# A change to a kernel

A Trainium2 kernel in raw Bass. Each change is traced through the code before it is run; then its result is given, and at the end why.

## The inputs

From the reference program:

~~~python
kernel_name = 'mk_xattn_ffn_d1_seqx_r4_236a9b'
_drawn_inputs = setup_inputs
def setup_inputs(seed: int=0):
    np.random.seed(seed)
    _w = jnp.asarray
    def _rec_inputs():
        import jax
        import jax.numpy as jnp
        _rk = jax.random.key(seed)
        x = -0.0002928 + 1 * jax.random.normal(jax.random.fold_in(_rk, 1), (2, 1024, 256), jnp.float32)
        _lenS = 1024 - jax.random.randint(jax.random.fold_in(_rk, 7), (2,), 0, max(1, 1024 // 4) + 1, jnp.int32)
        _lenS2 = 154 - jax.random.randint(jax.random.fold_in(_rk, 8), (2,), 0, max(1, 154 // 4) + 1, jnp.int32)
        _ctx_1024P = jax.random.normal(jax.random.fold_in(_rk, 11), (2, 16, 256), jnp.float32)
        _ctx_1024c = jax.random.dirichlet(jax.random.fold_in(_rk, 511), 0.3 * jnp.ones((16,), jnp.float32), (2, 154))
        _ctx_1024t = jnp.einsum('bsk,bkd->bsd', _ctx_1024c, _ctx_1024P)
        _ctx_1024t = _ctx_1024t * jax.lax.rsqrt(jnp.mean(jnp.square(_ctx_1024t)) + 1e-12) * 0.953939
        ctx_1024 = 0.000227908 + 0.99994 * (_ctx_1024t + 0.3 * jax.random.normal(jax.random.fold_in(_rk, 611), (2, 154, 256), jnp.float32))
        return (x, ctx_1024)
    x, ctx_1024 = _rec_inputs()
    def _L0_xattn_setup():
        import jax, jax.numpy as jnp
        import numpy as np
        HEADS = 16
        key = jax.random.key(seed)
        ks = jax.random.split(key, 6)
        b, n, m, dim = (2, 512, 128, 256)
        s = dim ** (-0.5)
        return {'x': jax.random.normal(ks[0], (b, n, dim), jnp.float32), 'mem': jax.random.normal(ks[1], (b, m, dim), jnp.float32), 'Wq': jax.random.normal(ks[2], (dim, dim), jnp.float32) * s, 'Wkv': jax.random.normal(ks[3], (dim, 2 * dim), jnp.float32) * s, 'Wout': jax.random.normal(ks[4], (dim, dim), jnp.float32) * s, 'bout': jnp.zeros((dim,), jnp.float32)}
    _L0_xattn_all = _L0_xattn_setup()
    _L0_xattn_in = {k: v for k, v in _L0_xattn_all.items() if k in ('Wq', 'Wkv', 'Wout', 'bout')}
    del _L0_xattn_all
    def _L0_ffn_setup():
        import jax, jax.numpy as jnp
        import numpy as np
        key = jax.random.key(seed)
        k0, k1, k2, k3 = jax.random.split(key, 4)
        B, S, D, F, E = (8, 512, 256, 512, 8)
        x = jax.random.normal(k0, (B, S, D), dtype=jnp.float32)
        Wg = jax.random.normal(k1, (D, E), dtype=jnp.float32) * 0.02
        W1 = jax.random.normal(k2, (E, D, F), dtype=jnp.float32) * 0.02
        W2 = jax.random.normal(k3, (E, F, D), dtype=jnp.float32) * 0.02
        return {'x': x, 'Wg': Wg, 'W1': W1, 'W2': W2}
    _L0_ffn_all = _L0_ffn_setup()
    _L0_ffn_in = {k: v for k, v in _L0_ffn_all.items() if k in ('Wg', 'W1', 'W2')}
    del _L0_ffn_all
    return {'x': x, 'ctx_1024': ctx_1024, 'L0_xattn_Wq': _L0_xattn_in['Wq'], 'L0_xattn_Wkv': _L0_xattn_in['Wkv'], 'L0_xattn_Wout': _L0_xattn_in['Wout'], 'L0_xattn_bout': _L0_xattn_in['bout'], 'L0_ffn_Wg': _L0_ffn_in['Wg'], 'L0_ffn_W1': _L0_ffn_in['W1'], 'L0_ffn_W2': _L0_ffn_in['W2']}
def setup_inputs(seed=0):
    import zlib
    import numpy as np
    out = dict(_drawn_inputs(seed))
    spreads = {'L0_xattn_bout': (0.0, 0.1)}
    factors = {'L0_ffn_Wg': 4.095, 'L0_ffn_W1': 3.907, 'L0_ffn_W2': 3.83}
    for name, (base, spread) in spreads.items():
        noise = np.random.default_rng([zlib.crc32(name.encode()), seed]).standard_normal(out[name].shape)
        drawn = base * np.exp(spread * noise) if base else spread * noise
        out[name] = jnp.asarray(drawn.astype(out[name].dtype))
    for name, factor in factors.items():
        out[name] = (out[name] * factor).astype(out[name].dtype)
    return out
~~~

## The kernel

This version passes the check below. Parts that the changes do not touch are left out, as marked.

~~~python
from contextlib import ExitStack
import concourse.bass as bass
from concourse import mybir
F32 = mybir.dt.float32
BF16 = mybir.dt.bfloat16
I32 = mybir.dt.int32
U32 = mybir.dt.uint32
U16 = mybir.dt.uint16
ALU = mybir.AluOpType
ACT = mybir.ActivationFunctionType
AX = mybir.AxisListType
P = 128
NB = 2
S = 1024
M = 154
D = 256
KT = D // P
H = 16
HD = D // H
NG = 4
GH = H // NG
J = M + S
JT = -(-J // P)
JP = JT * P
QT = S // P
T = NB * S
TT = T // P
E = 8
# ... lines 29 to 31 left out
NS = (T + E * (P - 1)) // P + 1
# ... lines 33 to 42 left out
XRING = 6
NST = 3
NS = -(-NS // RING) * RING
NS_MOST = (T // P + E // 2) // RING * RING
NOWHERE = 1 << 20
KROWS = NPROD * HD
SROWS = KROWS + 2
VC = 32
# ... lines 51 to 56 left out
STEPS = []
# ... lines 58 to 64 left out
NSTEP = len(STEPS)
# ... lines 66 to 80 left out
        c0 = c
# ... lines 82 to 87 left out
LAST = NB * NG - 1
def xattn_ffn(nc, x, ctx, Wq, Wkv, Wout, bout, Wg, W1, W2, out, rows_d, qd, kd, sums_d, recs_d, force_shift=False):
    es = ExitStack()
    with es:
        def sb(name, shape, dt=F32):
# ... lines 93 to 99 stand in the diff
        VN = NB * JT * D
# ... lines 101 to 107 stand in the diff
        c0 = GH * QT * 3
        mrow = piece_f[:, c0:c0 + GH * QT].rearrange("p (h q) -> p h q", h=GH)
        c0 += GH * QT
        shift = piece_f[:, c0:c0 + GH * QT].bitcast(BF16).rearrange("p (q h c) -> p q h c", q=QT, h=GH)
        c0 += GH * QT
        shiftT = piece_f[0:2 * GH, c0:c0 + S // 2].bitcast(BF16)
        mid = sb("mid", [P, NB * NG * S])
        xcT = mid[:, 0:NB * KT * JP].rearrange("p (b k n) -> p b k n", b=NB, k=KT)
        pk = mid[:, 0:NB * KT * S].rearrange("p (b k n) -> p b k n", b=NB, k=KT)
        raw = mid[:, NB * KT * S:NB * KT * S + S]
        den = mid[:, NB * KT * S + S:NB * KT * S + 2 * S]
        xn2a = mid[:, NB * KT * S + 2 * S:NB * KT * S + 2 * S + QT * D].rearrange("p (t n) -> p t n", t=QT)
        c0 = NB * KT * JP
        bias = mid[:, c0:c0 + D]
# ... lines 122 to 127 stand in the diff
        flat_t = sb("pbuf", [P, TT * XW])
        flat = flat_t[:, :]
        pbuf = flat[:, 0:2 * GH * S].rearrange("p (a h n) -> p a h n", a=2, h=GH)
        xn = flat[:, 0:TT * D].rearrange("p (t n) -> p t n", t=TT)
        xn2b = flat[:, 0:QT * D].rearrange("p (t n) -> p t n", t=QT)
        ctx_sb = flat[:, TT * D:TT * D + NB * 2 * D].rearrange("p (b t n) -> p b t n", b=NB, t=2)
        WK0 = TT * D
        c0 = WK0 + NB * 2 * D
        wq_sb = flat[:, c0:c0 + KT * D].rearrange("p (k n) -> p k n", k=KT)
        c0 += KT * D
# ... lines 138 to 144 stand in the diff
        tri = sb("tri", [P, P], BF16)
        heads = sb("heads", [P, P])
        same_e = sb("same_e", [P, P], BF16)
        prev_e = sb("prev_e", [P, P], BF16)
        before = sb("before", [P, P], BF16)
# ... lines 150 to 155 left out
        stats = sb("stats", [P, TT, 6])
        mv = sb("mv", [P, TT, 2])
        ve = sb("ve", [P, TT])
        rstd = sb("rstd", [P, TT])
# ... lines 160 to 168 left out
        ps = es.enter_context(nc.psum_tensor("ps", [P, 4096], F32))
        def bank(i):
            return ps[:, 512 * i:512 * i + 512]
# ... lines 172 to 186 left out
        w2_small = sem("w2_small")
# ... lines 188 to 193 left out
        dve_step = sem("dve_step")
# ... lines 195 to 198 left out
        tr_done = sem("tr_done")
        proj_ready = sem("proj_ready")
# ... lines 201 to 215 left out
        exp_done = sem("exp_done")
# ... lines 217 to 227 left out
        scaled = sem("scaled")
# ... lines 229 to 231 left out
        on_done = sem("on_done")
        back_ready = sem("back_ready")
        back_done = sem("back_done")
        wo_ready = sem("wo_ready")
        x1_done = sem("x1_done")
        xn2s_done = sem("xn2s_done")
# ... lines 238 to 247 stand in the diff
        pt_ready = sem("pt_ready")
# ... lines 249 to 278 left out
        def jobs_of(b):
            q = [[("q", b, m, n0, 512) for n0 in range(0, S, 512)] for m in range(KT)]
            k = [[("k", b, m, a, z - a) for (a, z) in ((0, M), (M, M + 512), (M + 512, J))] for m in range(KT)]
            v = [("v", b, t) for t in range(0, JT, 2)]
            flip = [[("t", b, q4, c) for c in range(KT)] for q4 in range(2)]
            if b == 0:
# ... lines 285 to 292 stand in the diff
            return bank((jn - len(JOBS)) % NBK)
        def flipped(b, end):
            return b * (1 + 2 * KT) + 1 + (KT * (min(end - M - 1, S - 1) // 512 + 1) if end > M else 0)
        QK = [n for n, j in enumerate(JOBS) if j[0] in "qk"]
        TR = [n for n, j in enumerate(JOBS) if j[0] in "tc"]
        VJ = [n for n, j in enumerate(JOBS) if j[0] == "v"]
        PER_HALF = 5
        PER_B = PER_HALF * KT
# ... lines 301 to 317 left out
        xT_sb = [work(D) for _ in range(2)]
# ... lines 319 to 333 stand in the diff
        route = [[v_st[i][:, :, :, :].rearrange("p t h c -> p (t h c)"), 0] for i in range(2)]
        route.append([flat[:, 2 * QT * D:2 * QT * D + JT * GH * VC], 0])
        def rwork(i, n):
            buf, at = route[i]
# ... lines 338 to 360 left out
        r_max = rwork(1, TT)
# ... lines 362 to 400 left out
        same_s = sb("same_s", [P, P], BF16)
# ... lines 402 to 408 stand in the diff
        def _(sp):
            xr = x.rearrange("b (t p) d -> p (b t) d", p=P)
            n = TT // 4
            for i in range(4):
                sp.dma_start(xres[:, i * n:(i + 1) * n, :], xr[:, i * n:(i + 1) * n, :]).then_inc(x_in[i], 16)
# ... lines 414 to 422 stand in the diff
                             ones_b[0:SROWS - KROWS, None, :].broadcast_to([SROWS - KROWS, GH * JP // P, P])).then_inc(ones_rows, 16)
                sp.dma_start(q_st[i][KROWS:SROWS, :, :].rearrange("p h n -> p (h n)").rearrange("p (a n) -> p a n", n=P),
                             zeros_b[0:SROWS - KROWS, None, :].broadcast_to([SROWS - KROWS, GH * S // P, P])).then_inc(ones_rows, 16)
            def store_pieces(i0, i1):
                for i in range(i0, i1):
                    kind, b, m, n0, w = JOBS[QK[i]]
# ... lines 429 to 473 left out
            def spread(g):
# ... lines 475 to 480 left out
                for r in range(GH):
                    at = GH * HD * pa + HD * r
# ... lines 483 to 486 left out
            for g in range(2 * NG - 1):
# ... lines 488 to 501 left out
                elif g == 4:
                    second_weights(range(0, E_EARLY))
            sp.wait_ge(v_in, 2 * NG)
            second_weights(range(E_EARLY, E))
            rd = rows_d.rearrange("(t p) n -> p t n", p=P)
# ... lines 507 to 517 stand in the diff
            fl = sp.value_load(more[0:1, 0:1], min_val=0, max_val=1)
# ... lines 519 to 521 left out
        @blk.gpsimd
# ... lines 523 to 528 stand in the diff
                                    base=0, pattern=[[-1, P]], channel_multiplier=1).then_inc(ident_made, 1)
# ... lines 530 to 571 left out
            def scale(g):
                b, k, at = g // NG, g % NG // 2, GH * HD * (g % 2)
                pool.wait_ge(v_in, min(g + 3, 2 * NG))
                pool.wait_ge(packed, 16 * GH * (g + 1))
                pool.wait_ge(den_in, 16 * GH * (g + 1))
                nc.gpsimd.tensor_tensor(pk[at:at + GH * HD, b, k, :], pk[at:at + GH * HD, b, k, :], den[at:at + GH * HD, :],
                                        ALU.mult).then_inc(scaled, 1)
                pool.wait_ge(scaled, g + 1)
            for g in range(2 * NG - 1):
                if g + 2 < 2 * NG:
                    pool.wait_ge(pv_done, (g + 1) * NSTEP + 2)
                    load_v(g % 2, (g + 2) // NG, (g + 2) % NG // 2)
# ... lines 584 to 590 stand in the diff
                                        bounds_check=T - 1, oob_is_err=False).then_inc(xs_in[k % XRING], 16)
# ... lines 592 to 612 left out
        def _(act):
# ... lines 614 to 619 left out
            act.dma_start(ctx_sb[0:M - P, :, 1, :], ctx[:, P:M, :].rearrange("b p d -> p b d")).then_inc(ctx_in, 16)
# ... lines 621 to 623 left out
            def square(i):
                w = JOBS[QK[i]][4]
                act.wait_ge(hi_done, i + 1)
                if i >= NSQ:
# ... lines 628 to 634 stand in the diff
                if job[0] == "t":
                    q4, k = job[2], job[3]
                    nc.scalar.copy(xcT[:, b, k, M + 512 * q4:M + 512 * q4 + 512], bk).then_inc(tr_done, 1)
# ... lines 638 to 643 stand in the diff
                    nc.scalar.copy(v_all[:, b, job[2]:job[2] + 2, :], bk.rearrange("p (t n) -> p t n", t=2)).then_inc(vcopy_done, 1)
                else:
                    w, sl = job[4], nqk % NPIECES
                    if nqk >= NPIECES:
                        act.wait_ge(qk_out[sl], 16 * (nqk // NPIECES))
                    nc.scalar.copy(piece[:, sl, 0, 0:w], bk[:, 0:w]).then_inc(hi_done, 1)
# ... lines 650 to 674 left out
            def take_raw(n, half):
# ... lines 676 to 679 left out
                else:
                    act.wait_ge(pv_done, 2 * NG * NSTEP + 2)
                nc.scalar.copy(raw[:, 512 * half:512 * half + 512], o_ps[:, 512 * half:512 * half + 512]).then_inc(last_raw, 1)
            def take_back(n, half):
                act.wait_ge(back_ready, n + 1)
                nc.scalar.copy(pk[GH * HD:P, 1, 1, 512 * half:512 * half + 512],
                               bank(BACK[half])[GH * HD:P, :]).then_inc(back_done, 1)
            def root2(n, t, w):
                act.wait_ge(ve2_done, n + 1)
                nc.scalar.activation(rstd[:, t:t + w], ve[:, t:t + w], ACT.Sqrt).then_inc(sqrt2_done, 1)
# ... lines 690 to 723 stand in the diff
            act.sem_inc(fg_done, 2)
# ... lines 725 to 729 left out
                                     accum_out=cnt_a[:, 0:1]).then_inc(acnt_done, 1)
# ... lines 731 to 736 stand in the diff
            nc.scalar.activation(warm[:, 4:5], ones_b[0:1, 0:1], ACT.Gelu)
# ... lines 738 to 741 left out
            def ffn_w(k):
                e = act.value_load(r_texp[0:1, k:k + 1], min_val=0, max_val=E - 1)
                act.wait_ge(fh_ready, k + 1)
                nc.scalar.copy(w1c_sb[k % 2], w1_sb[:, bass.ds(e * (KT * F), KT * F)]).then_inc(fw_done, 1)
# ... lines 746 to 753 left out
            def tiles(k0, k1):
# ... lines 755 to 767 left out
        def _(pe):
            pe.sem_inc(exp_done, NST)
# ... lines 770 to 772 left out
            def free_bank(jn):
                if jn in VJ:
                    pe.wait_ge(vcopy_done, VJ.index(jn) + 1)
                elif jn in TR:
# ... lines 777 to 782 stand in the diff
                pe.wait_ge(flag_done, b + 1)
                return pe.value_load(flag[0:1, b:b + 1], min_val=0, max_val=1)
            for jn, job in enumerate(JOBS):
                b, bk = job[1], job_bank(jn)
                if jn == len(JOBS) - 1:
# ... lines 788 to 790 left out
                if job[0] == "t":
                    q4, k = job[2], job[3]
                    for i in range(4):
                        pe.wait_ge(xn_done, b * QT + 4 * q4 + i + 1)
                        last = nc.tensor.transpose(bk[:, i * P:(i + 1) * P],
                                                   xn[:, b * QT + 4 * q4 + i, k * P:(k + 1) * P], ident[:, :])
                elif job[0] == "c":
                    pe.wait_ge(ident_made, 2)
                    pe.wait_ge(ctx_in, 32)
                    for k in range(KT):
                        nc.tensor.transpose(bk[:, k * M:k * M + P], ctx_sb[:, b, 0, k * P:(k + 1) * P], ident[:, :])
                        last = nc.tensor.transpose(bk[:, k * M + P:k * M + M],
                                                   ctx_sb[0:M - P, b, 1, k * P:(k + 1) * P], ident[0:M - P, 0:M - P])
                elif job[0] == "v":
                    t = job[2]
                    pe.wait_ge(w_in, 32)
                    pe.wait_ge(pad_done, 1)
                    pe.wait_ge(tr_done, flipped(b, (t + 2) * P))
                    for i in range(2):
# ... lines 810 to 815 stand in the diff
                    for m in range(KT):
                        for c in range(2):
                            at = (c * KT + m) * P
                            last = nc.tensor.matmul(bk[0:1, at:at + P], bpeak[:, b, m, c:c + 1], heads[:, :], start=True, stop=True)
                else:
# ... lines 821 to 823 left out
                    pe.wait_ge(tr_done, flipped(b, c0 + w))
                    for k in range(KT):
                        w_ap = (wq_sb if job[0] == "q" else wkv_sb)[:, k, m * P:(m + 1) * P]
                        last = nc.tensor.matmul(bk[:, 0:w], w_ap, xcT[:, b, k, c0:c0 + w],
# ... lines 828 to 833 left out
            def scores(pa, s, r, g0):
                pe.wait_ge(exp_done, (g0 * NSTEP + s) * GH + r + 1)
                for (t, q0, c0) in STEPS[s]:
                    for (a, z) in split_at_bank(c0, c0 + S - q0):
                        for c in range(0, P, 32):
                            last = nc.tensor.matmul(st_ps[(s * GH + r) % NST][c:c + 32, a:z],
                                                    k_st[pa][:, r, t * P + c:t * P + c + 32],
                                                    q_st[pa][:, r, q0 + a - c0:q0 + z - c0], start=True, stop=True,
                                                    skip_group_check=True)
# ... lines 843 to 863 left out
            def maxima(pa, g0):
# ... lines 865 to 881 left out
                for qt in range(QT):
                    last = nc.tensor.transpose(bt[:, qt * P:(qt + 1) * P],
# ... lines 884 to 891 left out
            def group(pa, g0, fl, before_g=None):
# ... lines 893 to 895 left out
                for s in range(NSTEP):
# ... lines 897 to 899 left out
                    scores(pa, s, NST, g0)
                    values_before(1, pa, s, g0, before_g)
            for g in range(2 * NG):
                if g == 2 * KT:
                    fl = shifted(1)
# ... lines 905 to 938 stand in the diff
                    at = (4 * half + i) * P
                    last = nc.tensor.transpose(bank(4 + half)[:, i * P:(i + 1) * P], raw[:, at:at + P], ident[:, :])
                last.then_inc(flip_ready, 1)
            def back(n, half):
                pe.wait_ge(on_done, n + 1)
# ... lines 944 to 989 stand in the diff
            pe.wait_ge(probs_done, 1)
            nc.tensor.transpose(bank(0)[:, 0:P], r_probs, ident[:, :]).then_inc(pt_ready, 1)
            for i in range(ROUNDS):
                at = bank(1 + i % 2)[:, 0:3]
                nc.tensor.matmul(at, ones_b[:, :], offset_b[:, 0:3], start=True, stop=False, skip_group_check=True)
# ... lines 995 to 997 left out
                nc.tensor.matmul(at[:, 2:3], same_h[:, :], cnt_a[:, 0:1], start=False, stop=True,
                                 skip_group_check=True).then_inc(tot_ready, 1)
            at = bank(5)[:, 0:1]
# ... lines 1001 to 1077 left out
        def _(v):
            steps = [0]
            def seq(ins):
                steps[0] += 1
                ins.then_inc(dve_step, 1)
                v.wait_ge(dve_step, steps[0])
# ... lines 1084 to 1102 left out
            def scale_rows(tiles, src, dst, done):
                for t in tiles:
                    nc.vector.tensor_scalar(dst(t), src(t), mv[:, t, 0:1], rstd[:, t:t + 1],
                                            ALU.subtract, ALU.mult).then_inc(done, 1)
# ... lines 1107 to 1173 left out
            def bound(b):
                v.wait_ge(norm_done, PER_B * (b + 1))
                for m in range(KT):
                    o = b * PER_B + m * PER_HALF
                    for c, (a, z) in enumerate([(o, o + 2), (o + 2, o + PER_HALF)]):
                        nc.vector.reduce_max(bpeak[:, b, m, c:c + 1], n2[:, a:z], AX.X).then_inc(bound_done, 1)
            def set_flag(b):
                jn = JOBS.index(("n", b))
                v.wait_ge(proj_ready, jn + 1)
                limit = (SAFE / SCALE) ** 2 if not force_shift else -1.0
                seq(nc.vector.tensor_copy(bsum, job_bank(jn)[0:1, 0:KT * P]))
# ... lines 1185 to 1190 stand in the diff
                elif i == 1:
                    means_of(2)
                    stats_of(3)
                elif i == 3:
# ... lines 1195 to 1204 left out
                elif i == 7:
                    head_constants()
                elif i == PER_B - 1:
                    bound(0)
                    expert_constants()
# ... lines 1210 to 1216 stand in the diff
                if i >= NREM:
                    v.wait_ge(low_done, i - NREM + 1)
                nc.vector.tensor_tensor(rem[:, i % NREM, 0:w], job_bank(QK[i])[:, 0:w],
                                        piece[:, i % NPIECES, 0, 0:w], ALU.subtract).then_inc(lo_done, 1)
                v.wait_ge(sq_done, i + 1)
                nc.vector.reduce_max(n2[:, n2_col(i):n2_col(i) + 1], sq[:, i % NSQ, 0:w], AX.X).then_inc(norm_done, 1)
# ... lines 1223 to 1225 left out
            def take_maxima(pa, g0):
# ... lines 1227 to 1240 left out
                nc.vector.tensor_tensor(shift[:, :, :, 1].rearrange("p q h -> p h q"), mrow[:, :, :], hi,
                                        ALU.subtract).then_inc(sh_done[pa], 1)
# ... lines 1243 to 1249 left out
            def masks(g0):
                for s in range(1, NSTEP):
                    if g0 == 0 and s == NSTEP - 2:
# ... lines 1253 to 1259 stand in the diff
                        for (t, q0, c0) in STEPS[s]:
                            w = min(P, S - q0)
                            off = 0
                            if t == 1:
                                w, off = 2 * P - M, M - P
                            a = pbuf[:, s % 2, r, c0:c0 + w]
                            last = nc.vector.scalar_tensor_tensor(a, a, 3.0e38, seen[:, off:off + w], ALU.min, ALU.mult)
                        last.then_inc(mask_done, 1)
            def take_outputs(g0):
                v.wait_ge(biased, TT)
                v.wait_ge(pv_done, g0 * NSTEP + NSTEP + 2)
# ... lines 1271 to 1282 left out
            for g in range(2 * NG):
# ... lines 1284 to 1299 stand in the diff
                    nc.vector.bn_aggr(mv[:, t, :], stats[:, t, :]).then_inc(dve_step, 1)
                    steps[0] += 1
                v.wait_ge(dve_step, steps[0])
                nc.vector.tensor_scalar_add(ve[:, t0:t0 + w], mv[:, t0:t0 + w, 1], EPS).then_inc(ve2_done, 1)
            def refine2(n, t0, n_t, shifted):
                a, w = rstd[:, t0:t0 + n_t], nt1[:, t0:t0 + n_t]
                v.wait_ge(sqrt2_done, n + 1)
                seq(nc.vector.reciprocal(a, a))
                seq(nc.vector.tensor_tensor(w, a, a, ALU.mult))
                seq(nc.vector.tensor_tensor(w, w, ve[:, t0:t0 + n_t], ALU.mult))
                seq(nc.vector.tensor_scalar(w, w, -0.5, 1.5, ALU.mult, ALU.add))
                seq(nc.vector.tensor_tensor(a, a, w, ALU.mult))
                if shifted:
                    nc.vector.scalar_tensor_tensor(shift2[:, t0:t0 + n_t], mv[:, t0:t0 + n_t, 0], -1.0, a,
                                                   ALU.mult, ALU.mult).then_inc(refined, 1)
            def divide(n, half):
                v.wait_ge(flip_ready, n + 1)
                src = bank(4 + half).rearrange("p (g c) -> p g c", c=VC)
# ... lines 1318 to 1345 stand in the diff
            seq(nc.vector.memset(r_one, 1.0))
# ... lines 1347 to 1349 left out
            seq(nc.vector.memset(r_ind[:, 0:TT], 0.0))
# ... lines 1351 to 1361 stand in the diff
            nc.vector.scalar_tensor_tensor(pr, pr, 0.5, r_max[:, :, None].broadcast_to([P, TT, E]),
                                           ALU.mult, ALU.mult).then_inc(probs_done, 1)
# ... lines 1364 to 1369 left out
            for half, shifts in enumerate(SHIFTS):
# ... lines 1371 to 1374 left out
                for n, w in enumerate(STEPS_OF[half]):
                    for j in range(1, 3):
                        last = nc.vector.tensor_scalar(r_junk[j], r_key[half], c[:, j:j + 1], 0.0, ALU.is_ge, ALU.add,
# ... lines 1378 to 1512 left out
~~~

## The check

Each version is built for the chip and then run in the instruction-level simulator with its race detector on. The run must end, and the outputs must be finite and agree with the reference within bounds. A version can fail by a data race, a semaphore race, a deadlock, NaN or inf, wrong values, a read of memory that it has not written, or a refusal by the build. The simulator fills memory that was never written with NaN and refuses most reads of bytes that still belong to an earlier tile.

## Change 1, to the kernel above

~~~diff
--- before.py
+++ after.py
@@ -93,7 +93,9 @@
             return es.enter_context(nc.sbuf_tensor(name, shape, dt))
         def sem(name):
             return es.enter_context(nc.semaphore(name))
-        xres = sb("xres", [P, TT, D])
+        xe = sb("xe", [P, TT, D + E])
+        xres = xe[:, :, 0:D]
+        lx = xe[:, :, D:]
         wts = sb("wts", [P, E * KT * F + E * FT * D])
         w1_sb = wts[:, 0:E * KT * F]
         w2_sb = wts[:, E * KT * F:]
@@ -101,7 +103,7 @@
         v_all = wts[:, E * KT * F + E * FT * D - VN:].rearrange("p (b t n) -> p b t n", b=NB, t=JT)
         E_EARLY = (E * FT * D - VN) // (FT * D)
         piece = w1_sb[:, 0:NPIECES * 3 * 512 // 2].bitcast(BF16).rearrange("p (a c n) -> p a c n", a=NPIECES, c=3)
-        piece_f = sb("piece_f", [P, 2304])
+        piece_f = sb("piece_f", [P, 2048])
         sq = piece_f[:, 0:NSQ * 256].bitcast(BF16).rearrange("p (a n) -> p a n", a=NSQ)
         bsum = piece_f[0:1, NSQ * 256:NSQ * 256 + KT * P]
         mx = piece_f[:, 0:GH * QT * 3].rearrange("p (h q j) -> p h q j", h=GH, q=QT)
@@ -122,6 +124,19 @@
         c0 += D
         icol = mid[:, c0:c0 + P].bitcast(I32)
         ic2 = mid[:, c0 + P:c0 + 2 * P].bitcast(I32)
+        c0 += 2 * P
+        mean_f = mid[:, c0:c0 + P]
+        c0 += P
+        woT = mid[:, c0:c0 + KT * D].rearrange("p (k n) -> p k n", k=KT)
+        c0 += KT * D
+        lxT = mid[:, c0:c0 + S // 2]
+        c0 += S // 2
+        wgc = mid[:, c0:c0 + KT * 32].rearrange("p (k e) -> p k e", k=KT)
+        c0 += KT * 32
+        bout_c = mid[:, c0:c0 + KT]
+        c0 += KT
+        bw = mid[:, c0:c0 + E]
+        std1 = mid[:, c0 + E:c0 + E + TT]
         q_st = [sb(f"q_st{i}", [SROWS, GH, S], BF16) for i in range(2)]
         k_st = [sb(f"k_st{i}", [SROWS, GH, JP], BF16) for i in range(2)]
         v_st = [sb(f"v_st{i}", [P, JT, GH, VC]) for i in range(2)]
@@ -138,7 +153,7 @@
         wkv_sb = flat[:, c0:c0 + KT * 2 * D].rearrange("p (k n) -> p k n", k=KT)
         c0 += KT * 2 * D
         rem = flat[:, c0:c0 + NREM * 512].rearrange("p (a n) -> p a n", a=NREM)
-        wout_sb = sb("wout_sb", [P, KT, D])
+        wout_sb = sb("wout_sb", [P, KT, D + E])
         wg_sb = sb("wg_sb", [P, KT, E])
         ident = sb("ident", [P, P])
         ident_b = sb("ident_b", [P, P], BF16)
@@ -238,10 +253,12 @@
         refined = sem("refined")
         ve2_done = sem("ve2_done")
         sqrt2_done = sem("sqrt2_done")
-        xn2_done = sem("xn2_done")
-        xt2_ready = sem("xt2_ready")
-        xt2_done = sem("xt2_done")
-        lg_ready = sem("lg_ready")
+        mean_made = sem("mean_made")
+        wgc_done = sem("wgc_done")
+        woT_done = sem("woT_done")
+        extra_done = sem("extra_done")
+        lxT_done = sem("lxT_done")
+        lx_done = sem("lx_done")
         lsub_done = sem("lsub_done")
         lexp_done = sem("lexp_done")
         probs_done = sem("probs_done")
@@ -285,8 +302,8 @@
                 return ([("c", b), k[0][0]] + flip[0] + [q[0][0], v[0], k[0][1], v[1]] + flip[1]
                         + [q[0][1], k[0][2], q[1][0], k[1][0], v[2], k[1][1], v[3], q[1][1], v[4], k[1][2]])
             return ([("c", b), k[0][0], k[1][0]] + flip[0] + [q[0][0], k[0][1]] + flip[1]
-                    + [("n", 0), q[0][1], v[0], k[0][2], q[1][0], q[1][1], k[1][1], k[1][2], v[1], v[2], v[3], v[4],
-                       ("n", 1)])
+                    + [("n", 0), q[0][1], ("s", b), ("w", b), v[0], k[0][2], ("l", b), q[1][0], ("g", b), q[1][1], ("m", b),
+                       k[1][1], k[1][2], v[1], v[2], v[3], v[4], ("n", 1)])
         JOBS = jobs_of(0) + jobs_of(1)
         NBK = 8
         def job_bank(jn):
@@ -319,15 +336,11 @@
         hT_sb = [work(F) for _ in range(2)]
         y_sb = [work(D) for _ in range(RING)]
         xs_sb = [work(XW) for _ in range(XRING)]
-        WTILES = [0, 2, 4, 6, 12, 14, 8, 10]
-        WBANK = [0, 1, 2, 3, 5, 2, 4, 3]
+        WTILES = list(range(QT)) + [12, 13, 14, 15, 8, 9, 10, 11]
+        WBANK = [0, 1, 2, 3, 1, 7, 2, 3] + [1, 7, 2, 3] * 2
         BACK = [1, 6]
-        FLIPPED = [0, 6, 5, 2, 0, 6, 4, 3]
-        NXT = 3
         HC = GH * HD
         on_sb = piece_f[:, 0:2 * 5 * HC].rearrange("p (a c) -> p a c", a=2)
-        c0 = 2 * 5 * HC
-        xt2_sb = piece_f[:, c0:c0 + NXT * 2 * D].rearrange("p (a n) -> p a n", a=NXT)
         w2c_sb = [flat[:, FT * D * (4 + i):FT * D * (5 + i)] for i in range(2)]
         w1c_sb = [piece_f[:, i * KT * F:(i + 1) * KT * F] for i in range(2)]
         TE = TT * E
@@ -402,7 +415,7 @@
         prev_s = heads[:, 0:P // 2].bitcast(BF16)
         unbefore = heads[:, P // 2:P].bitcast(BF16)
         warm = sb("warm", [1, 5])
-        c0 = 2 * 5 * HC + NXT * 2 * D
+        c0 = 2 * 5 * HC
         rec = piece_f[:, c0:c0 + 2 * 4 * GH].rearrange("p (a g) -> p a g", a=2)
         blk = es.enter_context(nc.Block())
         @blk.sync
@@ -414,9 +427,10 @@
                 if i == 1:
                     sp.dma_start(wq_sb[:, :, :], Wq.rearrange("(k p) n -> p k n", p=P)).then_inc(w_in, 16)
                     sp.dma_start(wkv_sb[:, :, :], Wkv.rearrange("(k p) n -> p k n", p=P)).then_inc(w_in, 16)
-            sp.dma_start(wout_sb[:, :, :], Wout.rearrange("(k p) n -> p k n", p=P)).then_inc(w2_small, 16)
+            sp.dma_start(wout_sb[:, :, 0:D], Wout.rearrange("(k p) n -> p k n", p=P)).then_inc(w2_small, 16)
             sp.dma_start(wg_sb[:, :, :], Wg.rearrange("(k p) n -> p k n", p=P)).then_inc(w2_small, 16)
             sp.dma_start(bias[:, :], bout.partition_broadcast(P)).then_inc(bias_in, 16)
+            sp.dma_start(bout_c, bout.rearrange("(k p) -> p k", p=P), allow_slow_non_contiguous=True).then_inc(w2_small, 16)
             sp.wait_ge(ones_made, 2)
             for i in range(2):
                 sp.dma_start(k_st[i][KROWS:SROWS, :, :].rearrange("p h n -> p (h n)").rearrange("p (a n) -> p a n", n=P),
@@ -507,11 +521,9 @@
             def rows_away(c, src):
                 sp.dma_start(rd[:, 4 * c:4 * c + 4, 0:D], src).then_inc(rows_sent, 16)
                 sp.dma_start(rd[:, 4 * c:4 * c + 4, D:2 * D], xres[:, 4 * c:4 * c + 4, :]).then_inc(rows_sent, 16)
-            for n, c in enumerate((0, 1, 3)):
+            for n, c in enumerate((0, 1, 3, 2)):
                 sp.wait_ge(xn2s_done, 4 * n + 4)
                 rows_away(c, (xn2a if c < 2 else xn2b)[:, 4 * (c % 2):4 * (c % 2) + 4, :])
-            sp.wait_ge(xn2_done, 4)
-            rows_away(2, xn2b[:, 0:4, :])
             for u in range(RING):
                 sp.wait_ge(sent[u], 16 * (NS_MOST // RING))
             sp.wait_ge(texp_done, 2)
@@ -523,6 +535,8 @@
         def _(pool):
             nc.gpsimd.memset(ones_b[:, :], 1.0).then_inc(ones_made, 1)
             nc.gpsimd.memset(zeros_b[:, :], 0.0).then_inc(ones_made, 1)
+            nc.gpsimd.memset(mean_f, -1.0 / D).then_inc(mean_made, 1)
+            nc.gpsimd.memset(wgc, 0.0).then_inc(mean_made, 1)
             nc.gpsimd.memset(ident[:, :], 0.0).then_inc(ident_made, 1)
             pool.wait_ge(ident_made, 1)
             nc.gpsimd.affine_select(out=ident[:, :], in_=ident[:, :], compare_op=ALU.not_equal, fill=1.0,
@@ -584,7 +598,6 @@
                 scale(g)
             pool.wait_ge(idx_done, 1)
             pool.wait_ge(rows_sent, 16 * 2 * (TT // 4))
-            pool.wait_ge(lg_ready, TT)
             def take(k):
                 pool.sem_inc(index_there, 1)
                 pool.indirect_dma_start(xs_sb[k % XRING], None, rows_d[:, :], bass.IndirectOffsetOnAxis(slot_tok[:, k:k + 1], 0),
@@ -628,7 +641,7 @@
                     act.wait_ge(norm_done, i - NSQ + 1)
                 nc.scalar.activation(sq[:, i % NSQ, 0:w], piece[:, i % NPIECES, 0, 0:w], ACT.Square).then_inc(sq_done, 1)
             for jn, job in enumerate(JOBS):
-                if job[0] == "n":
+                if job[0] in "nsgm":
                     continue
                 act.wait_ge(proj_ready, jn + 1)
                 bk, b = job_bank(jn), job[1]
@@ -638,6 +651,10 @@
                     nt += 1
                     if nt == KT:
                         root(1)
+                elif job[0] == "w":
+                    nc.scalar.copy(woT, bk.rearrange("p (k n) -> p k n", k=KT)).then_inc(woT_done, 1)
+                elif job[0] == "l":
+                    nc.scalar.copy(lxT, bk).then_inc(lxT_done, 1)
                 elif job[0] == "c":
                     nc.scalar.copy(xcT[:, b, :, 0:M], bk[:, 0:KT * M].rearrange("p (k n) -> p k n", k=KT)).then_inc(tr_done, 1)
                 elif job[0] == "v":
@@ -690,34 +707,22 @@
             def normal(t):
                 nc.scalar.activation((xn2a if t < QT else xn2b)[:, t % QT, :], xres[:, t, :], ACT.Identity,
                                      bias=shift2[:, t:t + 1], scale=rstd[:, t:t + 1]).then_inc(xn2s_done, 1)
-            def take_xt2(n):
-                act.wait_ge(xt2_ready, n + 1)
-                if n >= NXT:
-                    act.wait_ge(lg_ready, 2 * (n - NXT + 1))
-                nc.scalar.copy(xt2_sb[:, n % NXT, :], bank(FLIPPED[n])).then_inc(xt2_done, 1)
             take_raw(0, 1)
             take_raw(1, 0)
             take_back(0, 1)
             take_back(1, 0)
             root2(0, 0, QT)
             act.wait_ge(refined, 1)
-            for t in range(0, 4):
+            for t in range(0, QT):
                 normal(t)
-            take_xt2(0)
-            for t in range(4, 6):
-                normal(t)
-            take_xt2(1)
-            for t in range(6, 8):
-                normal(t)
-            take_xt2(2)
-            take_xt2(3)
-            root2(1, QT, QT)
+            root2(1, 12, 4)
             act.wait_ge(refined, 2)
             for t in range(12, 16):
                 normal(t)
-            for n in range(4, 8):
-                take_xt2(n)
+            root2(2, 8, 4)
             nc.scalar.activation(warm[:, 2:3], ones_b[0:1, 0:1], ACT.Exp)
+            act.wait_ge(refined, 3)
+            normal(8)
             act.wait_ge(lsub_done, 1)
             nc.scalar.activation(r_probs, r_probs, ACT.Exp).then_inc(lexp_done, 1)
             act.sem_inc(fx_done, 2)
@@ -731,6 +736,8 @@
             with nc.allow_low_precision(reason="counts of at most 128"):
                 for i in range(ROUNDS):
                     compare(i)
+                    if i < 3:
+                        normal(9 + i)
                 act.wait_ge(cand_made, ROUNDS + 1)
                 nc.scalar.activation(r_side, r_key[1], ACT.Sign, scale=-1.0, bias=cand[:, 0:1],
                                      accum_out=lt_n[:, 0:1]).then_inc(acnt_done, 1)
@@ -777,6 +784,16 @@
                     pe.wait_ge(tr_done, TR.index(jn) + 1)
                 elif jn in QK:
                     pe.wait_ge(lo_done, QK.index(jn) + 1)
+                elif JOBS[jn][0] == "s":
+                    pe.wait_ge(wgc_done, 1)
+                elif JOBS[jn][0] == "w":
+                    pe.wait_ge(woT_done, 1)
+                elif JOBS[jn][0] == "g":
+                    pe.wait_ge(extra_done, 2)
+                elif JOBS[jn][0] == "l":
+                    pe.wait_ge(lxT_done, 1)
+                elif JOBS[jn][0] == "m":
+                    pe.wait_ge(lx_done, 1)
                 else:
                     pe.wait_ge(flag_done, JOBS[jn][1] + 1)
             def shifted(b):
@@ -810,6 +827,37 @@
                         for k in range(KT):
                             last = nc.tensor.matmul(bk[:, i * D:(i + 1) * D], xcT[:, b, k, (t + i) * P:(t + i + 1) * P],
                                                     wkv_sb[:, k, D:2 * D], start=(k == 0), stop=(k == KT - 1))
+                elif job[0] == "s":
+                    pe.wait_ge(w2_small, 48)
+                    pe.wait_ge(mean_made, 2)
+                    for k in range(KT):
+                        last = nc.tensor.matmul(bk[:, 0:E], mean_f, wg_sb[:, k, :], start=(k == 0), stop=(k == KT - 1))
+                elif job[0] == "w":
+                    for k in range(KT):
+                        for i in range(KT):
+                            last = nc.tensor.transpose(bk[:, k * D + i * P:k * D + (i + 1) * P], wout_sb[:, i, k * P:(k + 1) * P],
+                                                       ident[:, :])
+                elif job[0] == "l":
+                    pe.wait_ge(wgc_done, 1)
+                    pe.wait_ge(tr_done, len(TR))
+                    for k in range(KT):
+                        for c in range(4):
+                            a = M + S // 2 * (c % 2)
+                            last = nc.tensor.matmul(bk[32 * c:32 * c + 32, :], wgc[:, k, :], xcT[:, c // 2, k, a:a + S // 2],
+                                                    start=(k == 0), stop=(k == KT - 1), skip_group_check=True)
+                elif job[0] == "g":
+                    pe.wait_ge(woT_done, 1)
+                    for i in range(KT):
+                        for k in range(KT):
+                            last = nc.tensor.matmul(bk[:, i * E:(i + 1) * E], woT[:, k, i * P:(i + 1) * P], wgc[:, k, 0:E],
+                                                    start=(k == 0), stop=(k == KT - 1))
+                    for k in range(KT):
+                        last = nc.tensor.matmul(bk[:, KT * E:(KT + 1) * E], bout_c[:, k:k + 1].broadcast_to([P, P]), wgc[:, k, 0:E],
+                                                start=(k == 0), stop=(k == KT - 1))
+                elif job[0] == "m":
+                    pe.wait_ge(lxT_done, 1)
+                    for i in range(4):
+                        last = nc.tensor.transpose(bk[:, i * P:(i + 1) * P], lxT[:, i * P:(i + 1) * P], ident[:, :])
                 elif job[0] == "n":
                     pe.wait_ge(heads_made, 1)
                     pe.wait_ge(bound_done, 2 * KT * (b + 1))
@@ -905,34 +953,18 @@
                 group(g % 2, g, fl, g - 1 if g else None)
             def wout(n):
                 t, b = WTILES[n], WTILES[n] // QT
-                for i in range(2):
-                    at = (t % QT + i) * P
-                    for k in range(KT):
-                        last = nc.tensor.matmul(bank(WBANK[n])[:, i * D:(i + 1) * D], pk[:, b, k, at:at + P], wout_sb[:, k, :],
-                                                start=(k == 0), stop=(k == KT - 1))
+                at = t % QT * P
+                for k in range(KT):
+                    last = nc.tensor.matmul(bank(WBANK[n])[:, 0:D + E], pk[:, b, k, at:at + P], wout_sb[:, k, :],
+                                            start=(k == 0), stop=(k == KT - 1))
                 last.then_inc(wo_ready, 1)
             pe.wait_ge(exp_done, 2 * NG * NSTEP * GH + NST - 2)
             pe.wait_ge(scaled, NG)
-            pe.wait_ge(w2_small, 32)
+            pe.wait_ge(extra_done, 2)
             wout(0)
             wout(1)
             for half in range(2):
                 values(1, NSTEP - 1, 2 * NG - 1, half)
-            def xt2(n, tiles):
-                for i, t in enumerate(tiles):
-                    src = (xn2a if t < QT else xn2b)[:, t % QT, :]
-                    for k in range(KT):
-                        last = nc.tensor.transpose(bank(FLIPPED[n])[:, (i * KT + k) * P:(i * KT + k + 1) * P],
-                                                   src[:, k * P:(k + 1) * P], ident[:, :])
-                last.then_inc(xt2_ready, 1)
-            def logits(n, tiles):
-                pe.wait_ge(xt2_done, n + 1)
-                for i, t in enumerate(tiles):
-                    for k in range(KT):
-                        last = nc.tensor.matmul(bank(7)[:, t * E:(t + 1) * E],
-                                                xt2_sb[:, n % NXT, (i * KT + k) * P:(i * KT + k + 1) * P], wg_sb[:, k, :],
-                                                start=(k == 0), stop=(k == KT - 1))
-                    last.then_inc(lg_ready, 1)
             def flip(n, half):
                 pe.wait_ge(last_raw, n + 1)
                 for i in range(4):
@@ -944,46 +976,27 @@
                 for i in range(4):
                     last = nc.tensor.transpose(bank(BACK[half])[:, i * P:(i + 1) * P], on_sb[:, half, i * HC:(i + 2) * HC], ident[:, :])
                 last.then_inc(back_ready, 1)
-            pe.wait_ge(exp_done, 2 * NG * NSTEP * GH + NST - 1)
+            pe.wait_ge(exp_done, 2 * NG * NSTEP * GH + NST)
             wout(2)
             wout(3)
-            pe.wait_ge(exp_done, 2 * NG * NSTEP * GH + NST)
             flip(0, 1)
             flip(1, 0)
+            pe.wait_ge(x1_done, 2)
+            wout(4)
+            wout(5)
             back(0, 1)
-            pe.wait_ge(x1_done, 2)
             back(1, 0)
-            pe.wait_ge(scaled, 2 * NG - 1)
-            pe.wait_ge(back_done, 1)
-            wout(4)
             pe.wait_ge(x1_done, 3)
-            wout(5)
-            pe.wait_ge(back_done, 2)
             wout(6)
             pe.wait_ge(x1_done, 4)
             wout(7)
-            order = [(0, 1), (2, 3), (4, 5), (6, 7), (8, 9), (12, 13), (10, 11), (14, 15)]
-            for n, tiles in enumerate(order):
-                if tiles[0] < QT:
-                    pe.wait_ge(xn2s_done, tiles[1] + 1)
-                elif tiles[0] >= 12:
-                    pe.wait_ge(xn2s_done, QT + tiles[1] - 11)
-                else:
-                    pe.wait_ge(xn2_done, tiles[1] - 7)
-                if n == 2:
-                    pe.wait_ge(x1_done, 5)
-                elif n == 3:
-                    pe.wait_ge(x1_done, 6)
-                elif n == 6:
-                    pe.wait_ge(x1_done, 7)
-                elif n == 7:
-                    pe.wait_ge(x1_done, 8)
-                elif n >= 4:
-                    pe.wait_ge(xt2_done, n - 3)
-                xt2(n, tiles)
-                if n >= 1:
-                    logits(n - 1, order[n - 1])
-            logits(7, order[7])
+            pe.wait_ge(scaled, 2 * NG - 1)
+            pe.wait_ge(back_done, 1)
+            for n in range(8, TT):
+                pe.wait_ge(x1_done, n - 3)
+                if n == 12:
+                    pe.wait_ge(back_done, 2)
+                wout(n)
             def keep_running(n):
                 for _ in range(n):
                     nc.tensor.matmul(bank(4)[:, 0:P], ones_b[:, :], same_e[:, :], start=True, stop=True)
@@ -1185,6 +1198,29 @@
                 seq(nc.vector.tensor_tensor(bsum, bsum, job_bank(jn)[0:1, KT * P:2 * KT * P], ALU.mult))
                 seq(nc.vector.reduce_max(bnd[0:1, 0:1], bsum, AX.X))
                 nc.vector.tensor_scalar(flag[0:1, b:b + 1], bnd[0:1, 0:1], limit, None, ALU.is_gt).then_inc(flag_done, 1)
+            def centre_gates():
+                jn = JOBS.index(("s", 1))
+                v.wait_ge(proj_ready, jn + 1)
+                v.wait_ge(mean_made, 2)
+                nc.vector.tensor_tensor(wgc[:, :, 0:E], wg_sb[:, :, :], job_bank(jn)[:, None, 0:E].broadcast_to([P, KT, E]),
+                                        ALU.add).then_inc(wgc_done, 1)
+            def fold_gates():
+                jn = JOBS.index(("g", 1))
+                v.wait_ge(proj_ready, jn + 1)
+                nc.vector.tensor_copy(wout_sb[:, :, D:], job_bank(jn)[:, 0:KT * E].rearrange("p (k e) -> p k e", k=KT)).then_inc(extra_done, 1)
+                nc.vector.tensor_copy(bw, job_bank(jn)[:, KT * E:(KT + 1) * E]).then_inc(extra_done, 1)
+                seq(nc.vector.tensor_tensor(std1, ve[:, :], rstd[:, :], ALU.mult))
+            def first_logits():
+                jn = JOBS.index(("m", 1))
+                v.wait_ge(proj_ready, jn + 1)
+                v.wait_ge(extra_done, 2)
+                for c in range(4):
+                    nc.vector.tensor_tensor(lx[:, 4 * c:4 * c + 4, :],
+                                            job_bank(jn).rearrange("p (i c e) -> p i c e", i=4, c=4)[:, :, c, 0:E],
+                                            std1[:, 4 * c:4 * c + 4, None].broadcast_to([P, 4, E]), ALU.mult).then_inc(dve_step, 1)
+                    steps[0] += 1
+                v.wait_ge(dve_step, steps[0])
+                nc.vector.tensor_tensor(lx, lx, bw[:, None, :].broadcast_to([P, TT, E]), ALU.add).then_inc(lx_done, 1)
             def between(i):
                 if i == 0:
                     stats_of(2)
@@ -1210,7 +1246,12 @@
                 elif i == PER_B + 3:
                     set_flag(0)
                 elif i == PER_B + 4:
+                    centre_gates()
                     order_constants()
+                elif i == PER_B + 6:
+                    fold_gates()
+                elif i == PER_B + 7:
+                    first_logits()
             for i in range(len(QK)):
                 kind, b, m, n0, w = JOBS[QK[i]]
                 v.wait_ge(hi_done, i + 1)
@@ -1253,7 +1294,7 @@
                         digit_constants()
                     if g0 == 1 and s == NSTEP - 1:
                         count_constants()
-                    if g0 > 0 and s == NSTEP - 2:
+                    if g0 > 0 and s == NSTEP - (3 if g0 == LAST else 2):
                         reciprocals(g0 - 1)
                     for r in range(GH):
                         v.wait_ge(exp_done, (g0 * NSTEP + s) * GH + r + 1 + NST)
@@ -1284,16 +1325,14 @@
                 if g % (2 * KT) == 0:
                     fl = v.value_load(flag[0:1, g // (2 * KT):g // (2 * KT) + 1], min_val=0, max_val=1)
                 group(g % 2, g, fl, g - 1 if g else None)
-            def x1_pair(n):
+            def x1_row(n):
                 t = WTILES[n]
                 v.wait_ge(wo_ready, n + 1)
-                x2 = xres[:, t:t + 2, :].rearrange("p t n -> p (t n)")
-                nc.vector.tensor_tensor(x2, x2, bank(WBANK[n]), ALU.add).then_inc(x1_done, 1)
+                nc.vector.tensor_tensor(xe[:, t, :], xe[:, t, :], bank(WBANK[n])[:, 0:D + E], ALU.add).then_inc(x1_done, 1)
             def stats2(n):
                 v.wait_ge(x1_done, n + 1)
-                for u in (WTILES[n], WTILES[n] + 1):
-                    nc.vector.bn_stats(stats[:, u, :], xres[:, u, :]).then_inc(dve_step, 1)
-                    steps[0] += 1
+                nc.vector.bn_stats(stats[:, WTILES[n], :], xres[:, WTILES[n], :]).then_inc(dve_step, 1)
+                steps[0] += 1
             def means2(t0, w):
                 v.wait_ge(dve_step, steps[0])
                 for t in range(t0, t0 + w):
@@ -1318,28 +1357,41 @@
                 seq(nc.vector.reciprocal(rec[:, half, :], src[:, :, HD]))
                 nc.vector.tensor_tensor(on_sb[:, half, HC:].rearrange("p (g d) -> p g d", d=HD), src[:, :, 0:HD],
                                         rec[:, half, :, None].broadcast_to([P, 4 * GH, HD]), ALU.mult).then_inc(on_done, 1)
-            x1_pair(0)
-            x1_pair(1)
+            x1_row(0)
+            x1_row(1)
             seq(nc.vector.memset(on_sb[:, :, 0:HC], 0.0))
             stats2(0)
+            stats2(1)
+            x1_row(2)
+            x1_row(3)
             divide(0, 1)
             divide(1, 0)
-            x1_pair(2)
-            x1_pair(3)
-            stats2(1)
             stats2(2)
             stats2(3)
+            x1_row(4)
+            x1_row(5)
+            stats2(4)
+            stats2(5)
+            x1_row(6)
+            stats2(6)
+            x1_row(7)
+            stats2(7)
             means2(0, QT)
-            x1_pair(4)
-            x1_pair(5)
+            x1_row(8)
             refine2(0, 0, QT, True)
-            x1_pair(6)
-            x1_pair(7)
-            for n in range(4, 8):
-                stats2(n)
-            means2(QT, QT)
-            refine2(1, QT, QT, True)
-            scale_rows(range(8, 12), lambda t: xres[:, t, :], lambda t: xn2b[:, t - QT, :], xn2_done)
+            x1_row(9)
+            stats2(8)
+            x1_row(10)
+            stats2(9)
+            x1_row(11)
+            stats2(10)
+            stats2(11)
+            means2(12, 4)
+            x1_row(12)
+            refine2(1, 12, 4, True)
+            x1_row(13)
+            stats2(12)
+            stats2(13)
             seq(nc.vector.tensor_tensor(lower_e, before[:, :], prev_e[:, :], ALU.subtract))
             seq(nc.vector.tensor_scalar(lower_e, lower_e, 1.0 / TT, None, ALU.mult))
             seq(nc.vector.tensor_scalar(ident_2, ident_b[:, :], 2.0, None, ALU.mult))
@@ -1351,11 +1403,16 @@
             seq(nc.vector.tensor_scalar(fcol_n, fcol[:, :], -1.0, None, ALU.mult))
             seq(nc.vector.tensor_scalar(r_mark, fcol[:, 0:NS], float(P), TO_TILES, ALU.mult, ALU.add))
             seq(nc.vector.tensor_scalar(r_tilev, fcol[:, 0:TT], float(P), float(T), ALU.mult, ALU.subtract))
-            v.wait_ge(lg_ready, TT)
-            lg = bank(7)[:, 0:TE].rearrange("p (t e) -> p t e", e=E)
+            x1_row(14)
+            stats2(14)
+            x1_row(15)
+            stats2(15)
+            means2(8, 4)
+            refine2(2, 8, 4, True)
             pr = r_probs.rearrange("p (e t) -> p t e", e=E)
-            seq(nc.vector.reduce_max(r_max, lg, AX.X))
-            nc.vector.tensor_tensor(pr, lg, r_max[:, :, None].broadcast_to([P, TT, E]), ALU.subtract).then_inc(lsub_done, 1)
+            seq(nc.vector.tensor_tensor(pr, lx, rstd[:, :, None].broadcast_to([P, TT, E]), ALU.mult))
+            seq(nc.vector.reduce_max(r_max, pr, AX.X))
+            nc.vector.tensor_tensor(pr, pr, r_max[:, :, None].broadcast_to([P, TT, E]), ALU.subtract).then_inc(lsub_done, 1)
             v.wait_ge(lexp_done, 1)
             seq(nc.vector.reduce_sum(r_max, pr, AX.X))
             seq(nc.vector.reciprocal(r_max, r_max))
~~~

### Trace

1. Hunks, in order.
- `xres` becomes part of `xe [P,16,264]`, with `lx` as the last 8 columns.
- `piece_f` shrinks from 2304 to 2048 words.
- `mid` gains `mean_f, woT, lxT, wgc, bout_c, bw, std1`.
- `wout_sb` widens to D+E.
- Four semaphores go and six come.
- `JOBS` gains s, w, l, g, m in batch 1.
- `WTILES` and `WBANK` are rewritten for 16 single tiles. `FLIPPED` and `xt2_sb` go; `BACK = [1, 6]` stays.
- SP: the `Wout` slice, `bout_c`, and the row order 0, 1, 3, 2.
- Pool: two memsets; the `lg_ready` wait goes.
- ACT: copies for w and l; `take_xt2` goes; `normal` is reordered.
- PE: `free_bank` cases, the new jobs, a 264-column `wout`, and a rewritten tail without `xt2`/`logits`.
- DVE: `centre_gates`, `fold_gates`, `first_logits`, `x1_row`, new tail order; `reciprocals` moves for LAST.

2. Space. `xe` adds 16*8*4 = 512 bytes and `wout_sb` 64, while `piece_f` loses 1024, so the total falls. In `mid`: xcT 5120, bias to 5376, icol/ic2 to 5632, mean_f to 5760, woT to 6272, lxT to 6784, wgc to 6848, bout_c 6850, bw 6858, std1 6874, below 8192. In `piece_f`, `w1c_sb` needs 2*1024 = 2048 exactly, and `on_sb` 640 plus `rec` 32 fits. `den` (5120 to 6144) and `xn2a` (6144 to 8192) overlay the new scratch, but the scratch is last read in the job phase, and `den` and `xn2a` belong to the attention and tail phases. The exact first `den` write is in lines left out.

3. Do the new jobs lock up? Batch 0 has 20 jobs and batch 1 has 27, 47 in all. In batch 1: n0 is 29, q01 30, s 31, w 32, v0 33, k02 34, l 35, q10 36, g 37, q11 38, m 39, k11 40. The QK index of q01 is 14 = PER_B+4, so `centre_gates` comes right after q01's work and waits for s (31), which needs only w_small, mean_made and bank 23's release. q10 is index 16, where `fold_gates` waits for g (37); g needs `woT_done` and n0's flag, set at index 13. q11 is index 17, where `first_logits` waits for m (39). m needs `lxT_done`, and l needs `wgc_done` and every TR, the last being job 28. No cycle.

4. Are the operands legal and written? `wgc` is zeroed over 32 columns by Pool, then 0:E written by DVE after `mean_made` 2; l reads it after `wgc_done`. l writes quadrants 32c to 32c+32, so all 128 partitions of `lxT` are filled. Its groups run in different quadrants, and the Trainium skill's PSUM page says clearing is per bank and quadrant. `bout_c` is one of three DMAs on `w2_small`, and 48 is the full count of those. `wout_sb[:, :, D:]` is written before `extra_done` 2, which the PE awaits before `wout(0)`. `lx` is written by `first_logits` before `lx_done`; DVE's later `x1_row` follows that in-order work, with the attention waits between.

5. Algebra. `mean_f` times `wg` subtracts the column mean, so x@wgc equals std*(xn@wgc). `first_logits` forms that plus `bw`, and `wout` adds o@Wout@wgc. Multiplying by the final `rstd` gives the logits. The shape is right.

6. Tail banks. `wout(0), wout(1)` use banks 0, 1; `wout(2), wout(3)` use 2, 3 behind a wait now stricter than before (NST rather than NST-1). `flip` fills banks 5 and 4 after `last_raw`. `wout(5)` uses bank 7; `o_ps`'s definition is left out, but both `flip` waits already cover its two raw copies.

7. The printed PE order next is: `pe.wait_ge(x1_done, 2)`, `wout(4)`, `wout(5)`, `back(0, 1)`, `back(1, 0)`, `pe.wait_ge(x1_done, 3)`. `WBANK[4]` is 1. Waiting for x1_done 2 covers `x1_row(1)`'s read of bank 1, so `wout(4)`'s write itself is safe. `back(1, 0)` has half 0, and `BACK[0]` is also 1. Is `x1_row(4)` ordered before it?

8. `back` waits only on `on_done >= n+1`: `on_done` 2 for the second call. DVE's order is x1_row(2), x1_row(3), `divide(0, 1)`, `divide(1, 0)`, stats2(2), stats2(3), `x1_row(4)`. So `on_done` reaches 2 at `divide(1, 0)`, ahead of `x1_row(4)` in DVE's queue. PE may then transpose into columns 0:512 of bank 1, on all 128 partitions, while DVE reads columns 0:264 there for tile 4. No printed wait links them: the old `x1_done, 2` sits before `wout(4)` now, and the next wait is `x1_done, 3`, which also does not cover row 4. The divides even precede `x1_row(4)` on its own engine, so `back` is naturally released first.

9. Is there a wait in the unprinted part of `back`? Its def and wait are printed, and the loop follows at once in the diff, so none. `wo_ready` 5 orders `wout(4)` before the read but nothing after it. The Trainium skill's PSUM page says TensorE write and VectorE read of one bank and quadrant collide, so either overlap or overwrite is unsafe.

10. A second place: `wout(8)` also targets bank 1. It waits `x1_done` 5 and `back_done` 1, while `take_back(1, 0)`, ACT's read of bank 1 columns, gives `back_done` 2, awaited only at n == 12. Thus ACT's read and that write are unordered as well. Other reuse: `wout(6)` on bank 2 after x1_done 3, `wout(7)` on bank 3 after 4, and n >= 9 after n-3, the read of row n-4. These close.

11. Row stores: SP order 0, 1, 3, 2 matches `normal` 0..7, 12..15, 8..11. `refine2(2)` gives `refined` 3 before `normal(8)`. Dropping `lg_ready` from Pool removes no other printed dependency on those rows, since `rows_sent` remains.

12. Ranking: the unordered pair in step 8 is met first, on every schedule, since `wout(8)` of step 10 stands behind `back(1, 0)` in PE's order and waits for `x1_done` 5, which `x1_row(4)` gives. Wrong tile-4 values would follow from it, but the race detector should report the bank 1 conflict first. The forecast is a data race.

Verdict before the run: it fails with a data race (chance of passing: 4 in 100).

### Result

The version failed with a data race.

~~~text
PsumBankConflict: PSUM bank conflict (core 0): PE WRITE(ps) and the earlier DVE READ(ps) both use PSUM bank 1, partitions 0-31, and nothing orders them: the earlier instruction is DVE instruction #492 and engine PE is only synchronized with DVE instructions through #489.
Prior Instruction I-9814 : DVE TensorTensor wait:S[wo_ready]>=5 out=[dt.float32@xe_set+1056:[[4224, 128], [1, 264]]] in=[dt.float32@xe_set+1056:[[4224, 128], [1, 264]], dt.float32@ps_set+512:[[4096, 128], [1, 264]]] op=AluOpType.add  update:S[x1_done]++1
Current Instruction I-7011 :  PE Matmult wait:S[on_done]>=2 out=[dt.float32@ps_set+512:[[4096, 128], [1, 128]]] in=[dt.float32@ident_set:[[128, 128], [1, 128]], dt.float32@piece_f_set:[[2048, 128], [1, 128]]] start_tensor_calc=True stop_tensor_calc=True is_transpose=True tile_size=(128, 128) tile_position=(0, 0) 
~~~

## Trying a fix

Steps 7 and 8 found it: the PE Matmult waiting `on_done` >= 2 is `back(1, 0)`; DVE #492, waiting `wo_ready` >= 5, is `x1_row(4)`; PE is synchronized through #489 only. Bank 0, unused after `wout(0)`, must replace `BACK[0]`'s bank 1; this also cures step 10.

~~~diff
--- before.py
+++ after.py
@@ -339,5 +339,5 @@
         WTILES = list(range(QT)) + [12, 13, 14, 15, 8, 9, 10, 11]
         WBANK = [0, 1, 2, 3, 1, 7, 2, 3] + [1, 7, 2, 3] * 2
-        BACK = [1, 6]
+        BACK = [0, 6]
         HC = GH * HD
         on_sb = piece_f[:, 0:2 * 5 * HC].rearrange("p (a c) -> p a c", a=2)
~~~

Bank 0's only earlier tail reader is `x1_row(0)`, covered by the `x1_done` 2 wait before `back(1, 0)`. `take_back(1, 0)` ends before `back_done` 2, which PE awaits long before transposing `r_probs` into bank 0. Bank 1 then passes only between `wout` and `x1_row`, with `x1_done` guarding each reuse. No count or space changes. The remaining risk is a later fault hidden by this one, in the ranking or left-out expert code; a pass is likely. Chance of passing: 88 in 100.

The patched version passed the check.

The pass confirms the cure: `back(1, 0)` no longer touches the bank that `x1_row(4)` reads; the patched version was not run on a chip. No wait is added and no printed overlap given up. "unused after `wout(0)`" is false: `r_probs` is transposed into `bank(0)` later. "must" is too strong, since waits could also order bank 1. "only between" omits `bank(1 + i % 2)`.

## Why change 1 failed

The deciding rule, from the message and the Trainium skill's PSUM page, is that a TensorE write and a VectorE access to one bank and quadrant must be ordered. That page reports error 1004 and bad data on collision, and the transpose could also overwrite tile 4's product before it is added, so a chip is at risk (not run).

Before the change, bank 1's only `wout` was the second, read by `x1_pair(1)`, and `pe.wait_ge(x1_done, 2)` stood directly before `back(1, 0)`.

The trace in hindsight. The trace's forecast was right, and steps 7 and 8 decided it. Step 3 is false in "bank 23's release": PSUM has 8 banks, and job 31 takes bank (31-47) mod 8 = 0, previously used by job 23. The semaphore it calls `w_small` is `w2_small` in the code (`pe.wait_ge(w2_small, 48)`). The no-cycle conclusion is unaffected. Step 10's second fault is real by the printed lines: `wout(8)` writes bank 1 after `back_done` 1, while `take_back(1, 0)`'s ACT read of bank 1 gives `back_done` 2. No run shows it separately. The patched version lacks it, since that read moves to bank 0. Step 6 leaves `o_ps` undefined because its lines are left out. The pass answers the remaining doubts in the simulator only.

To carry over. When a rescheduling gives a PSUM bank a new matmul result, check each pair of accesses to that bank by two engines whose quadrants meet. Confirm that a wait, direct or through other engines, orders the later access after the end of the earlier one, not merely after some earlier instruction in that engine's queue.
